# A change to a kernel

A Trainium2 kernel in Tile. Each change is traced through the code before it is run; then its result is given, and at the end why.

## The inputs

From the reference program:

~~~python
kernel_name = 'mk_gps_d1_gnn_r16_01db31'
~~~

The reference program's inputs, by name, type and shape:

~~~text
x: float32 [3125, 256]
src: int32 [53125]
dst: int32 [53125]
edge_weight: float32 [53125]
L0_gnn_W: float32 [256, 256]
L0_gnn_b: float32 [256]
L0_mix_Wq: float32 [256, 256]
L0_mix_Wk: float32 [256, 256]
L0_mix_Wv: float32 [256, 256]
L0_mix_Wm: float32 [256, 256]
L0_mix_W1: float32 [512, 512]
L0_mix_W2: float32 [512, 256]
L0_mix_g1: float32 [256]
L0_mix_b1: float32 [256]
L0_mix_g2: float32 [256]
L0_mix_b2: float32 [256]
L0_ffn_gate_w: float32 [256, 16]
L0_ffn_gate_b: float32 [16]
L0_ffn_w1: float32 [16, 256, 512]
L0_ffn_w2: float32 [16, 256, 512]
L0_ffn_w3: float32 [16, 512, 256]
~~~

## The kernel

This version passes the check below. Parts that the changes do not touch are left out, as marked.

~~~python
from contextlib import ExitStack, nullcontext
import concourse.bass as bass
import concourse.tile as tile
from concourse import mybir
from concourse._compat import with_exitstack
from concourse.masks import make_identity
F32 = mybir.dt.float32
BF16 = mybir.dt.bfloat16
I32 = mybir.dt.int32
AF = mybir.ActivationFunctionType
ALU = mybir.AluOpType
AX = mybir.AxisListType
PSUM = bass.MemoryType.PSUM
DRAM = bass.MemoryType.DRAM
N = 3125
C = 256
E = 53125
P = 128
V = 125
NT = N // V
H = 8
D = C // H
NE = 16
F = 512
BS = 256
LANES = 128
NB = (2 * N + NE * (BS - 1)) // BS
NL = NB * BS // LANES
SURE = 32
EJ = E // V
GN = 5
NG = N // GN
GC = NG // V
WIN = 128
PARTS = ((0, 8), (8, 16), (16, NT))
RND = 12582912.0
ATT_EPS = 1e-6
LN_EPS = 1e-5
GROUP = 4
@with_exitstack
def tile_gps_layer(ctx: ExitStack, tc: tile.TileContext, a: dict, out: bass.AP):
    nc = tc.nc
    const = ctx.enter_context(tc.tile_pool(name="const", bufs=1))
    small = ctx.enter_context(tc.tile_pool(name="small", bufs=4))
    dram = ctx.enter_context(tc.tile_pool(name="dram", bufs=1, space=DRAM))
    xn_d = dram.tile([NT * P, C], F32, name="xn_d")
    y_d = dram.tile([NT * P, C], F32, name="y_d")
    first_d = dram.tile([NG, 1], I32, name="first_d")
    adj_d = [dram.tile([P, 25, t1 - t0, P], F32, name=f"adj_d{i}") for i, (t0, t1) in enumerate(PARTS)]
    def row_bcast(src, n, name):
        t = const.tile([P, n], F32, name=name)
        nc.scalar.dma_start(t, bass.AP(tensor=src.tensor, offset=src.offset, ap=[[0, P], [1, n]]))
        return t
    def rsqrt(var, n):
        v = small.tile([P, NT], F32, name="rs_v")[:, :n]
        hv = small.tile([P, NT], F32, name="rs_h")[:, :n]
        bits = small.tile([P, NT], I32, name="rs_b")[:, :n]
        y = small.tile([P, NT], F32, name="rs_y")[:, :n]
        s = small.tile([P, NT], F32, name="rs_s")[:, :n]
        nc.vector.tensor_scalar(v, var, LN_EPS, None, op0=ALU.add)
        nc.vector.tensor_scalar(hv, v, -0.5, None, op0=ALU.mult)
        nc.vector.tensor_scalar(bits, v.bitcast(I32), 1, None, op0=ALU.logical_shift_right)
        nc.vector.tensor_scalar(y.bitcast(I32), bits, -1.0, float(0x5F3759DF), op0=ALU.mult, op1=ALU.add)
        for _ in range(3):
            nc.vector.tensor_tensor(s, y, y, op=ALU.mult)
            nc.vector.tensor_tensor(s, s, hv, op=ALU.mult)
            nc.vector.scalar_tensor_tensor(y, s, 1.5, y, op0=ALU.add, op1=ALU.mult)
        return y
    def stats(mv, src):
        st = small.tile([P, 6], F32, name="bn_st")
        nc.vector.bn_stats(st, src)
        nc.vector.bn_aggr(mv, st)
    def rounded(to, src, by, shift):
        nc.vector.tensor_scalar(to, src, 1.0 / by, -shift / by, op0=ALU.mult, op1=ALU.add)
        nc.vector.tensor_scalar(to, to, RND, RND, op0=ALU.add, op1=ALU.subtract)
    def placed(node, pool, shape, name):
        hi = pool.tile(shape, F32, name=f"{name}_a")
        rounded(hi, node, 125.0, 62.0)
        r = pool.tile(shape, F32, name=f"{name}_r")
        nc.vector.scalar_tensor_tensor(r, hi, -125.0, node, op0=ALU.mult, op1=ALU.add)
        t = pool.tile(shape, F32, name=f"{name}_t")
        rounded(t, r, 5.0, 2.0)
        nc.vector.scalar_tensor_tensor(r, t, -5.0, r, op0=ALU.mult, op1=ALU.add)
        row = pool.tile(shape, F32, name=f"{name}_p")
        nc.vector.scalar_tensor_tensor(row, r, 25.0, hi, op0=ALU.mult, op1=ALU.add)
        return t, r, row
    ident = const.tile([128, 128], F32, name="ident")
    make_identity(nc, ident)
    x_all = const.tile([P, NT, C], F32, name="x_all")
    iota_p = const.tile([128, P], F32, name="iota_p")
    nc.gpsimd.iota(iota_p, pattern=[[1, P]], base=0, channel_multiplier=0, allow_small_or_imprecise_dtypes=True)
    ones = const.tile([P, P], F32, name="ones")
    nc.gpsimd.memset(ones, 1.0)
    before = const.tile([V, V], F32, name="before")
    nc.gpsimd.affine_select(out=before, in_=ones[:V, :V], pattern=[[1, V]], compare_op=ALU.is_gt, fill=0.0,
                            base=0, channel_multiplier=-1)
    key_q = const.tile([128, GC, V], F32, name="key_q")
    key_l = const.tile([128, GC, V], F32, name="key_l")
    key_w = const.tile([128, GC, V], F32, name="key_w")
    loops = const.tile([1, 1], I32, name="loops")
    logits = const.tile([P, NT, NE], F32, name="logits")
    mv_g = const.tile([P, NT, 2], F32, name="mv_g")
    from_i = const.tile([LANES, NL], I32, name="from_i")
    to_i = const.tile([LANES, NL], I32, name="to_i")
    share = const.tile([LANES, NL], F32, name="share")
    eid = const.tile([1, NB], I32, name="eid")
    n_blk = const.tile([1, 1], I32, name="n_blk")
# ... lines 108 to 110 left out
    w_first = first.enter_context(tc.tile_pool(name="w_first", bufs=1))
    dst_sb = w_first.tile([V, EJ], I32, name="dst_sb")
# ... lines 113 to 115 left out
    wcat = w_first.tile([128, 2, 3 * C], F32, name="wcat")
    for i, name in enumerate(("gnn_WT", "Wk", "Wv")):
        nc.scalar.dma_start(wcat[:, :, i * C : (i + 1) * C], a[name].rearrange("(k p) o -> p k o", p=128))
    wq = w_first.tile([128, 2, C], F32, name="wq")
    nc.scalar.dma_start(wq, a["Wq"].rearrange("(k p) o -> p k o", p=128))
    wm = w_first.tile([128, 2, C], F32, name="wm")
    nc.scalar.dma_start(wm, a["Wm"].rearrange("(k p) o -> p k o", p=128))
    w1 = w_first.tile([128, 4, F], F32, name="w1")
    nc.scalar.dma_start(w1, a["W1"].rearrange("(k p) o -> p k o", p=128))
    w2 = w_first.tile([128, 4, C], F32, name="w2")
    nc.scalar.dma_start(w2, a["W2"].rearrange("(k p) o -> p k o", p=128))
    g1 = const.tile([128, 2], F32, name="g1")
    nc.scalar.dma_start(g1, a["g1"])
    b1 = const.tile([128, 2], F32, name="b1")
# ... lines 130 to 134 left out
    gate_w = const.tile([128, 2, NE], F32, name="gate_w")
    nc.scalar.dma_start(gate_w, a["gate_w"].rearrange("(k p) e -> p k e", p=128))
    cb = const.tile([P, C], F32, name="cb")
    nc.vector.tensor_tensor(cb, b2, gnn_b, op=ALU.add)
    xnT = w_first.tile([128, 2, NT * P], F32, name="xnT")
    y_all = w_first.tile([P, NT, C], F32, name="y_all")
    kvz = w_first.tile([128, 2, 132], F32, name="kvz")
    work = first.enter_context(tc.tile_pool(name="work", bufs=3))
    ps = ExitStack()
    adj_ps = ps.enter_context(tc.tile_pool(name="adj_ps", bufs=2, space=PSUM))
    a_ps = ps.enter_context(tc.tile_pool(name="a_ps", bufs=2, space=PSUM))
    kv = ExitStack()
    kv_ps = kv.enter_context(tc.tile_pool(name="kv_ps", bufs=1, space=PSUM))
    with tc.tile_pool(name="prep", bufs=1) as prep:
        thr = prep.tile([V, GC], F32, name="thr")
        nc.gpsimd.iota(thr, pattern=[[GN * V, GC]], base=0, channel_multiplier=GN,
                       allow_small_or_imprecise_dtypes=True)
        heads = prep.tile([V, V], F32, name="heads")
        d0 = prep.tile([V, 1], F32, name="d0")
        nc.vector.tensor_copy(d0, dst_sb[:, 0:1])
        nc.vector.tensor_scalar(heads, ident[:V, :V], d0, None, op0=ALU.mult)
        ph = adj_ps.tile([128, 4, P], F32, name="pa")[:V, 0, :V]
        nc.tensor.matmul(ph, lhsT=ones[:V, :V], rhs=heads, start=True, stop=True)
        cmp_h = prep.tile([V, GC, V], F32, name="cmp_h")
        row_f = prep.tile([V, GC], F32, name="row_f")
        shape = [V, GC, V]
# ... lines 161 to 164 left out
        row_i = prep.tile([V, GC], I32, name="row_i")
        nc.vector.tensor_copy(row_i, row_f)
        rows = prep.tile([V, GC, EJ], I32, name="rows")
# ... lines 168 to 171 left out
        cmp_r = prep.tile([V, GC, EJ], BF16, name="cmp_r")
        start_f = prep.tile([V, GC], F32, name="start_f")
        shape = [V, GC, EJ]
        nc.vector.tensor_tensor(cmp_r, rows, thr[:, :, None].to_broadcast(shape), op=ALU.is_lt)
        nc.vector.tensor_reduce(start_f, cmp_r, AX.X, ALU.add)
        nc.vector.scalar_tensor_tensor(start_f, row_f, float(EJ), start_f, op0=ALU.mult, op1=ALU.add)
        nc.vector.tensor_scalar(start_f, start_f, float(E - WIN), None, op0=ALU.min)
        start_i = prep.tile([V, GC], I32, name="start_i")
        nc.vector.tensor_copy(start_i, start_f)
        nc.sync.dma_start(first_d.rearrange("(i r) o -> r (i o)", r=V), start_i)
        win = prep.tile([V, GC, WIN, 3], I32, name="win")
# ... lines 183 to 186 left out
        shape = [V, GC, WIN]
        src_f = prep.tile(shape, F32, name="src_f")
        nc.vector.tensor_copy(src_f, win[:, :, :, 0])
        tile_s, _, row_s = placed(src_f, prep, shape, "src")
        dd = prep.tile(shape, F32, name="dd")
        nc.vector.tensor_tensor(dd, win[:, :, :, 1], thr[:, :, None].to_broadcast(shape), op=ALU.subtract)
        ok = prep.tile(shape, F32, name="ok")
        nc.vector.tensor_scalar(ok, dd, 0.0, None, op0=ALU.is_ge)
        nc.vector.scalar_tensor_tensor(ok, dd, float(GN - 1), ok, op0=ALU.is_le, op1=ALU.mult)
        key = prep.tile(shape, F32, name="key")
        nc.vector.scalar_tensor_tensor(key, tile_s, float(GN), dd, op0=ALU.mult, op1=ALU.add)
        nc.vector.scalar_tensor_tensor(key, key, 1.0, ok, op0=ALU.add, op1=ALU.mult)
        nc.vector.tensor_scalar(key, key, -1.0, None, op0=ALU.add)
        taken = prep.tile([V, 1], F32, name="taken")
        nc.vector.tensor_reduce(taken, ok.rearrange("p i e -> p (i e)"), AX.X, ALU.add)
        wgt = prep.tile(shape, F32, name="wgt")
        nc.vector.tensor_copy(wgt, win.bitcast(F32)[:, :, :, 2])
        for name, of, to in (("q", key, key_q), ("l", row_s, key_l), ("w", wgt, key_w)):
            for i0, n in ((0, 4), (4, 1)):
                pk = adj_ps.tile([128, 4, P], F32, name="pa")[:, :, :V]
# ... lines 207 to 209 left out
        pt = adj_ps.tile([128, 4, P], F32, name="pa")[0:1, 0, 0:1]
        nc.tensor.matmul(pt, lhsT=taken, rhs=ones[:V, 0:1], start=True, stop=True)
        missed = prep.tile([1, 1], F32, name="missed")
        nc.vector.tensor_scalar(missed, pt, float(E), float(EJ), op0=ALU.is_lt, op1=ALU.mult)
        nc.vector.tensor_copy(loops, missed)
    nbr = first.enter_context(tc.tile_pool(name="nbr", bufs=3))
    half = ExitStack()
    hot = half.enter_context(tc.tile_pool(name="hot", bufs=3))
    def adjacency(part, at, to):
        q, lo, w = (at(k.rearrange("p i r -> p (i r)")) for k in (key_q, key_l, key_w))
        n = q.shape[1]
        shape = [128, n, P]
        of = iota_p[:, None, :].to_broadcast(shape)
        hq = hot.tile([128, 4, P], F32, name="hq")
        nc.vector.tensor_tensor(hq[:, :n, :], of, q[:, :, None].to_broadcast(shape), op=ALU.is_equal)
        hl = hot.tile([128, 4, P], F32, name="hl")
        nc.vector.tensor_tensor(hl[:, :n, :], of, lo[:, :, None].to_broadcast(shape), op=ALU.is_equal)
        hw = hot.tile([128, 4, P], F32, name="hw")
        nc.gpsimd.tensor_tensor(hw[:, :n, :], hq[:, :n, :], w[:, :, None].to_broadcast(shape), op=ALU.mult)
        pa = adj_ps.tile([128, 4, P], F32, name="pa")
        for j in range(n):
            nc.tensor.matmul(pa[:, j, :], lhsT=hw[:, j, :], rhs=hl[:, j, :], start=True, stop=True)
        rows = hot.tile([128, 4, P], F32, name="adj")
# ... lines 233 to 235 left out
    for part, (t0, t1) in enumerate(PARTS):
# ... lines 237 to 245 left out
    def adjacencies(n):
        for _ in range(min(n, len(todo))):
            adjacency(*todo.pop(0))
    pkv = kv_ps.tile([128, 2, 129], F32, name="pkv")
    mv = w_first.tile([P, NT, 2], F32, name="mv")
    for t in range(NT):
# ... lines 252 to 257 left out
        xn = work.tile([P, C], F32, name="xn")
# ... lines 259 to 261 left out
        ptr = a_ps.tile([128, 2, P], F32, name="tok", bufs=3)
# ... lines 263 to 265 left out
        pyk = a_ps.tile([P, 2 * C], F32, name="big")
        pv = a_ps.tile([P, C], F32, name="tok", bufs=3)
# ... lines 268 to 273 left out
        v_sb = work.tile([P, 2, 129], F32, name="v_sb")
        nc.vector.memset(v_sb[:, :, 128:129], 1.0)
        nc.scalar.activation(v_sb[:, :, :128], pv.rearrange("p (c v) -> p c v", c=2), AF.Copy, scale=1.0 / N)
        ek = work.tile([P, C], F32, name="ek")
        nc.vector.tensor_scalar(ek, pyk[:, C:], 0.0, None, op0=ALU.min)
        nc.scalar.activation(ek, ek, AF.Exp)
        k_sb = work.tile([P, C], F32, name="k_sb")
# ... lines 281 to 284 left out
        nc.gpsimd.tensor_tensor(xn, xn, cb, op=ALU.add)
# ... lines 286 to 293 left out
    sel = loop.enter_context(tc.tile_pool(name="sel", bufs=1))
    at_f = const.tile([V, 1], F32, name="at_f")
    nc.gpsimd.iota(at_f, pattern=[[0, 1]], base=0, channel_multiplier=1, allow_small_or_imprecise_dtypes=True)
    n_loops = nc.values_load(loops[0:1, 0:1], min_val=0, max_val=EJ)
    with tc.For_i(0, n_loops, 1) as it:
        r = sel.tile([V, 3], I32, name="r")
        nc.sync.dma_start(r, a["edges"][bass.ds(it * V, V), :])
        dst_f = sel.tile([V, 1], F32, name="l_dst")
        nc.vector.tensor_copy(dst_f, r[:, 1:2])
        grp = sel.tile([V, 1], F32, name="l_grp")
        rounded(grp, dst_f, 5.0, 2.0)
        grp_i = sel.tile([V, 1], I32, name="l_grp_i")
        nc.vector.tensor_copy(grp_i, grp)
        at_i = sel.tile([V, 1], I32, name="l_at")
        nc.gpsimd.indirect_dma_start(out=at_i, out_offset=None, in_=first_d[:, :],
                                     in_offset=bass.IndirectOffsetOnAxis(ap=grp_i[:, 0:1], axis=0))
        past = sel.tile([V, 1], F32, name="l_past")
        nc.vector.tensor_tensor(past, at_f, at_i, op=ALU.subtract)
        nc.vector.tensor_scalar(at_f, at_f, float(V), None, op0=ALU.add)
        took = sel.tile([V, 1], F32, name="l_took")
        nc.vector.tensor_scalar(took, past, 0.0, None, op0=ALU.is_ge)
        nc.vector.scalar_tensor_tensor(took, past, float(WIN), took, op0=ALU.is_lt, op1=ALU.mult)
# ... lines 316 to 318 left out
        nc.vector.scalar_tensor_tensor(t_d, t_d, float(P), p_d, op0=ALU.mult, op1=ALU.add)
        row_d = sel.tile([V, 1], I32, name="l_row")
        nc.vector.tensor_copy(row_d, t_d)
        g = sel.tile([V, C], F32, name="l_g")
        nc.gpsimd.indirect_dma_start(out=g, out_offset=None, in_=y_d[:, :],
                                     in_offset=bass.IndirectOffsetOnAxis(ap=row_d[:, 0:1], axis=0))
        src1 = sel.tile([V, 1], F32, name="l_src")
# ... lines 326 to 328 left out
        for t in range(NT):
            one = sel.tile([V, P], F32, name="l_one")
            nc.vector.tensor_scalar(one, iota_p[:V, :], p_s, took, op0=ALU.is_equal, op1=ALU.mult)
            pg = a_ps.tile([P, C], F32, name="tok", bufs=3)
# ... lines 333 to 337 left out
    b_ps = ps.enter_context(tc.tile_pool(name="b_ps", bufs=1, space=PSUM))
    mix = half.enter_context(tc.tile_pool(name="mix", bufs=2))
    def neighbours(part, t):
        t0, t1 = PARTS[part]
        size = 125 * (t1 - t0) * P
        rows = nbr.tile([P, NT - PARTS[-1][0], P], F32, name="nbr")[:, : t1 - t0, :]
        flat = adj_d[part].rearrange("q a t l -> (q a t l)")[t * size : t * size + P * (t1 - t0) * P]
        nc.sync.dma_start(rows, flat.rearrange("(p t l) -> p t l", p=P, l=P))
        return rows
    def messages(part, t, n):
        t0, t1 = PARTS[part]
        pb = b_ps.tile([P, 2, C], F32, name="pb")
        for i in range(n):
            rows = neighbours(part, t + i)
            for k in range(t0, t1):
                nc.tensor.matmul(pb[:, i, :], lhsT=rows[:, k - t0, :], rhs=y_all[:, k, :],
                                 start=(k == t0 and i == 0), stop=(k == t1 - 1), skip_group_check=True)
        nc.vector.tensor_tensor(x_all[:, t : t + n, :], x_all[:, t : t + n, :], pb[:, :n, :], op=ALU.add)
    early = [(part, t, min(2, NT - t)) for part in range(len(PARTS) - 1) for t in range(0, NT, 2)]
    def mixer(t0, nt):
        w = nt * P
        c0 = t0 * P
        qT = mix.tile([128, 2, GROUP * P], F32, name="qT")
        for c in range(2):
            pq = a_ps.tile([128, 512], F32, name="big")
# ... lines 363 to 365 left out
            eq = mix.tile([128, GROUP * P], F32, name="eq")
# ... lines 367 to 369 left out
        mv = small.tile([P, GROUP, 2], F32, name="mv_m")
        mw = mix.tile([P, GROUP, C], F32, name="mw")
        for i in range(nt):
            cols = slice(i * P, (i + 1) * P)
            pm = a_ps.tile([P, 2, 132], F32, name="tok", bufs=3)
            for c in range(2):
                nc.tensor.matmul(pm[:, c, :], lhsT=qT[:, c, cols], rhs=kvz[:, c, :], start=True, stop=True)
            z = small.tile([P, H], F32, name="z")
# ... lines 378 to 380 left out
            msg = work.tile([P, C], F32, name="msg")
# ... lines 382 to 388 left out
            ptr = a_ps.tile([128, 2, P], F32, name="tok", bufs=3)
            for k in range(2):
                nc.tensor.transpose(ptr[:, k, :], msg[:, k * 128 : (k + 1) * 128], ident)
            msgT = work.tile([128, 2, P], F32, name="msgT")
            nc.scalar.copy(msgT, ptr)
            pw = a_ps.tile([P, C], F32, name="tok", bufs=3)
# ... lines 395 to 399 left out
        mT = mix.tile([128, 2, GROUP * P], F32, name="mT", bufs=1)
        for i in range(nt):
            nc.vector.tensor_scalar(mw[:, i, :], mw[:, i, :], mv[:, i, 0:1], rstd[:, i : i + 1],
                                    op0=ALU.subtract, op1=ALU.mult)
            ptr = a_ps.tile([128, 2, P], F32, name="tok", bufs=3)
# ... lines 405 to 409 left out
        hT = mix.tile([128, 4, GROUP * P], F32, name="hT", bufs=1)
        for j in range(4):
            ph = a_ps.tile([128, 512], F32, name="big")
# ... lines 413 to 417 left out
        mv2 = small.tile([P, GROUP, 2], F32, name="mv_m2")
        hw = mix.tile([P, GROUP, C], F32, name="mw")
        for i in range(nt):
            po = a_ps.tile([P, C], F32, name="tok", bufs=3)
# ... lines 422 to 442 left out
    dense = ExitStack()
    d_ps = dense.enter_context(tc.tile_pool(name="d_ps", bufs=3, space=PSUM))
    g_ps = dense.enter_context(tc.tile_pool(name="g_ps", bufs=2, space=PSUM))
    def last_messages(t):
        part = len(PARTS) - 1
        t0, t1 = PARTS[part]
        rows = neighbours(part, t)
        pg = d_ps.tile([P, C], F32, name="pg")
        for k in range(t0, t1):
            nc.tensor.matmul(pg, lhsT=rows[:, k - t0, :], rhs=y_all[:, k, :], start=(k == t0), stop=(k == t1 - 1))
        nc.vector.tensor_tensor(x_all[:, t, :], x_all[:, t, :], pg, op=ALU.add)
        stats(mv_g[:, t, :], x_all[:, t, :])
        nc.scalar.dma_start(out[t * P : (t + 1) * P, :], x_all[:, t, :])
    def gate(t0, n):
        rstd = rsqrt(mv_g[:, t0 : t0 + n, 1], n)
        for t in range(t0, t0 + n):
            xn = work.tile([P, C], F32, name="xn")
            nc.vector.tensor_scalar(xn, x_all[:, t, :], mv_g[:, t, 0:1], rstd[:, t - t0 : t - t0 + 1],
                                    op0=ALU.subtract, op1=ALU.mult)
            nc.sync.dma_start(xn_d[t * P : (t + 1) * P, :], xn)
            ptr = g_ps.tile([128, 2, P], F32, name="ptr")
            for k in range(2):
                nc.tensor.transpose(ptr[:, k, :], xn[:, k * 128 : (k + 1) * 128], ident)
            xT = work.tile([128, 2, P], F32, name="msgT")
            nc.scalar.copy(xT, ptr)
            pl = g_ps.tile([P, NE], F32, name="pl")
            for k in range(2):
                nc.tensor.matmul(pl, lhsT=xT[:, k, :], rhs=gate_w[:, k, :], start=(k == 0), stop=(k == 1))
            nc.vector.tensor_tensor(logits[:, t, :], pl, gate_b, op=ALU.add)
    done = 0
    for t in range(NT):
        last_messages(t)
        if t - done >= 5:
            gate(done, 5)
            done += 5
    gate(done, NT - done)
    dense.close()
    first.close()
    ew = ctx.enter_context(tc.tile_pool(name="ew", bufs=6))
    with tc.tile_pool(name="route", bufs=1) as route, tc.tile_pool(name="r_work", bufs=3) as r_work, tc.tile_pool(
        name="r_ps", bufs=1, space=PSUM
    ) as r_ps:
        full = [V, NT, NE]
        def over_e(t):
            return t[:, :, None].to_broadcast(full)
        def over_t(t):
            return t[:, None, :].to_broadcast(full)
        def top(name):
            return route.tile([V, NT], F32, name=name)
        prb = route.tile(full, F32, name="prb")
        tmp = route.tile(full, F32, name="tmp")
        m = top("m")
        nc.vector.tensor_reduce(m, logits[:V], AX.X, ALU.max)
        nc.vector.tensor_tensor(prb, logits[:V], over_e(m), op=ALU.subtract)
        nc.scalar.activation(prb, prb, AF.Exp)
        nc.vector.tensor_reduce(m, prb, AX.X, ALU.add)
        nc.vector.reciprocal(m, m)
        nc.vector.tensor_tensor(prb, prb, over_e(m), op=ALU.mult)
        rev = route.tile([V, NE], F32, name="rev")
        nc.gpsimd.iota(rev, pattern=[[-1, NE]], base=NE, channel_multiplier=0, allow_small_or_imprecise_dtypes=True)
        hot, val = [], []
        for i in range(2):
            v = top(f"val{i}")
            nc.vector.tensor_reduce(v, prb, AX.X, ALU.max)
            nc.vector.tensor_tensor(tmp, prb, over_e(v), op=ALU.is_equal)
            nc.vector.tensor_tensor(tmp, tmp, over_t(rev), op=ALU.mult)
            r = top(f"idx{i}")
            nc.vector.tensor_reduce(r, tmp, AX.X, ALU.max)
            o = route.tile(full, F32, name=f"hot{i}")
            nc.vector.tensor_tensor(o, over_t(rev), over_e(r), op=ALU.is_equal)
            if i == 0:
                nc.vector.scalar_tensor_tensor(prb, o, -2.0, prb, op0=ALU.mult, op1=ALU.add)
            hot.append(o)
            val.append(v)
        s = top("sum")
        nc.vector.tensor_tensor(s, val[0], val[1], op=ALU.add)
        nc.vector.reciprocal(s, s)
        prob = route.tile([V, NT, 2], F32, name="prob")
        for i in range(2):
            nc.vector.tensor_tensor(prob[:, :, i], val[i], s, op=ALU.mult)
        both = route.tile(full, F32, name="both")
        nc.vector.tensor_tensor(both, hot[0], hot[1], op=ALU.add)
        both_f = both.rearrange("p t e -> p (t e)")
        p_in = r_ps.tile(full, F32, name="p_in")
        nc.tensor.matmul(p_in.rearrange("p t e -> p (t e)"), lhsT=before, rhs=both_f, start=True, stop=True)
        p_all = r_ps.tile(full, F32, name="p_all")
        nc.tensor.matmul(p_all.rearrange("p t e -> p (t e)"), lhsT=ones[:V, :V], rhs=both_f, start=True, stop=True)
        cum = route.tile([V, NT + 1, NE], F32, name="cum")
        nc.vector.memset(cum[:, 0, :], 0.0)
        for t in range(NT):
            nc.vector.tensor_tensor(cum[:, t + 1, :], cum[:, t, :], p_all[:, t, :], op=ALU.add)
        cnt_i = route.tile([V, NE], I32, name="cnt_i")
        nc.vector.tensor_scalar(cnt_i, cum[:, NT, :], float(BS - 1), None, op0=ALU.add)
        blk_i = route.tile([V, NE], I32, name="blk_i")
        nc.vector.tensor_scalar(blk_i, cnt_i, 8, None, op0=ALU.logical_shift_right)
        blk = route.tile([V, NE + 1], F32, name="blk")
        nc.vector.memset(blk[:, 0:1], 0.0)
        for e in range(NE):
            nc.vector.tensor_tensor(blk[:, e + 1 : e + 2], blk[:, e : e + 1], blk_i[:, e : e + 1], op=ALU.add)
        b_id = route.tile([1, NB], F32, name="b_id")
        nc.gpsimd.iota(b_id, pattern=[[1, NB]], base=0, channel_multiplier=0, allow_small_or_imprecise_dtypes=True)
        past = route.tile([1, NB, NE], F32, name="past")
        nc.vector.tensor_tensor(past, b_id[:, :, None].to_broadcast([1, NB, NE]),
                                blk[0:1, None, 1:].to_broadcast([1, NB, NE]), op=ALU.is_ge)
        eid_f = route.tile([1, NB], F32, name="eid_f")
        nc.vector.tensor_reduce(eid_f, past, AX.X, ALU.add)
        nc.vector.tensor_scalar(eid, eid_f, float(NE - 1), None, op0=ALU.min)
        nc.vector.tensor_copy(n_blk, blk[0:1, NE:])
        base = route.tile([V, NE], F32, name="base")
        nc.vector.tensor_scalar(base, blk[:, :NE], float(BS), None, op0=ALU.mult)
        place = route.tile(full, F32, name="place")
        nc.vector.tensor_tensor(place, p_in, cum[:, :NT, :], op=ALU.add)
        nc.vector.tensor_tensor(place, place, over_t(base), op=ALU.add)
        pos_f = route.tile([V, NT, 2], F32, name="pos_f")
        for i in range(2):
            nc.vector.tensor_tensor(tmp, place, hot[i], op=ALU.mult)
            nc.vector.tensor_reduce(pos_f[:, :, i], tmp, AX.X, ALU.add)
        pos = route.tile([V, NT, 2], I32, name="pos")
        nc.vector.tensor_copy(pos, pos_f)
        blk_of = route.tile([V, NT, 2], I32, name="blk_of")
        nc.vector.tensor_scalar(blk_of, pos, 7, None, op0=ALU.logical_shift_right)
        blk_f = route.tile([V, NT, 2], F32, name="blk_f")
        nc.vector.tensor_copy(blk_f, blk_of)
        nc.vector.scalar_tensor_tensor(pos_f, blk_f, float(-LANES), pos_f, op0=ALU.mult, op1=ALU.add)
        lane_i = route.tile([V, LANES], F32, name="lane_i")
        nc.gpsimd.iota(lane_i, pattern=[[1, LANES]], base=0, channel_multiplier=0, allow_small_or_imprecise_dtypes=True)
        row_1 = route.tile([V, NT], F32, name="row_1")
        nc.gpsimd.iota(row_1, pattern=[[P, NT]], base=1, channel_multiplier=1, allow_small_or_imprecise_dtypes=True)
        places = r_ps.tile([LANES, 2, NL], F32, name="places")
        n_at, at_once = 0, 5
        for t in range(0, NT, at_once):
            shape = [V, at_once * 2, LANES]
            lane = r_work.tile(shape, F32, name="lane", bufs=2)
            nc.vector.tensor_tensor(
                lane, lane_i[:, None, :].to_broadcast(shape),
                pos_f.rearrange("p t i -> p (t i)")[:, t * 2 : (t + at_once) * 2, None].to_broadcast(shape),
                op=ALU.is_equal)
            shape = [V, at_once * 2, NL]
            at_b = r_work.tile(shape, F32, name="at_b", bufs=2)
            nc.vector.tensor_tensor(
                at_b, lane_i[:, None, :NL].to_broadcast(shape),
                blk_f.rearrange("p t i -> p (t i)")[:, t * 2 : (t + at_once) * 2, None].to_broadcast(shape),
                op=ALU.is_equal)
            both_b = r_work.tile([V, at_once * 2, 2, NL], F32, name="both_b", bufs=2)
            for i in range(2):
                shape = [V, at_once, NL]
                nc.gpsimd.tensor_tensor(both_b[:, i::2, 0, :], at_b[:, i::2, :],
                                        row_1[:, t : t + at_once, None].to_broadcast(shape), op=ALU.mult)
                nc.vector.tensor_tensor(both_b[:, i::2, 1, :], at_b[:, i::2, :],
                                        prob[:, t : t + at_once, i, None].to_broadcast(shape), op=ALU.mult)
            for i in range(at_once * 2):
                nc.tensor.matmul(places, lhsT=lane[:, i, :], rhs=both_b[:, i, :, :],
                                 start=(n_at == 0), stop=(n_at == 2 * NT - 1))
                n_at += 1
        nc.scalar.copy(share, places[:, 1, :])
        got = route.tile([LANES, NL], F32, name="got")
        nc.vector.tensor_copy(got, places[:, 0, :])
        nc.vector.tensor_scalar(from_i, got, -1.0, 0.0, op0=ALU.add, op1=ALU.max)
        spare = route.tile([LANES, 1], F32, name="spare")
        nc.gpsimd.iota(spare, pattern=[[0, 1]], base=NT * P + 1, channel_multiplier=1,
                       allow_small_or_imprecise_dtypes=True)
        empty = route.tile([LANES, NL], F32, name="empty")
        nc.vector.tensor_scalar(empty, got, 0.0, spare, op0=ALU.is_equal, op1=ALU.mult)
        nc.vector.scalar_tensor_tensor(to_i, got, -1.0, empty, op0=ALU.add, op1=ALU.add)
    with tc.tile_pool(name="ex", bufs=2) as ex, tc.tile_pool(name="e_ps", bufs=2, space=PSUM) as e_ps:
        def experts(b0, b1):
            loaded = None
            rows, weights, xTs, hids = {}, {}, {}, {}
            def fetch(b):
                nonlocal loaded
                xb = ex.tile([LANES, 2, C], F32, name="xb", bufs=4)
                for r in range(2):
                    at = from_i[:, 2 * b + r : 2 * b + r + 1]
                    nc.gpsimd.indirect_dma_start(out=xb[:, r, :], out_offset=None, in_=xn_d[:, :],
                                                 in_offset=bass.IndirectOffsetOnAxis(ap=at, axis=0))
                with tc.issue_after(loaded.ins) if loaded is not None else nullcontext():
                    e = nc.sync.value_load(eid[0:1, b : b + 1], min_val=0, max_val=NE - 1)
                wt = ew.tile([128, 3, 2 * F], F32, name="wt")
                loaded = nc.sync.dma_start(wt, a["w123"][bass.ds(e, 1)].rearrange("o p (w f) -> p (o w) f", w=3))
                weights[b], rows[b] = wt, xb
            def turn(b):
                xb = rows.pop(b)
                ptr = e_ps.tile([128, 2, BS], F32, name="ptr")
                for k in range(2):
                    for r in range(2):
                        nc.tensor.transpose(ptr[:, k, r * LANES : (r + 1) * LANES],
                                            xb[:, r, k * 128 : (k + 1) * 128], ident)
                xTs[b] = ex.tile([128, 2, BS], F32, name="xTb")
                nc.vector.tensor_copy(xTs[b], ptr)
            def up(b, half):
                pre = []
                for i in range(2):
                    p = e_ps.tile([128, 2, BS], F32, name=f"ph{i}")
# ... lines 636 to 641 left out
                if half == 0:
                    hids[b] = ex.tile([128, 4, BS], F32, name="hid")
# ... lines 644 to 646 left out
            def down(b):
                po = e_ps.tile([LANES, 2, C], F32, name="po")
                yb = ex.tile([LANES, 2, C], F32, name="yb")
                for r in range(2):
                    for k in range(4):
                        nc.tensor.matmul(po[:, r, :], lhsT=hids[b][:, k, r * LANES : (r + 1) * LANES],
                                         rhs=weights[b][:, 2, k * C : (k + 1) * C], start=(k == 0), stop=(k == 3))
                    at = 2 * b + r
                    nc.vector.tensor_scalar(yb[:, r, :], po[:, r, :], share[:, at : at + 1], None, op0=ALU.mult)
                    nc.gpsimd.indirect_dma_start(out=out[:, :],
                                                 out_offset=bass.IndirectOffsetOnAxis(ap=to_i[:, at : at + 1], axis=0),
                                                 in_=yb[:, r, :], in_offset=None, compute_op=ALU.add)
# ... lines 659 to 675 left out
def kernel(**inputs):
# ... lines 677 to 694 left out
    for name, v in given.items():
        v = np.ascontiguousarray(v)
        arrays[f"in_{name}"] = v
        aps[name] = nc.dram_tensor(f"in_{name}", v.shape, mybir.dt.from_np(v.dtype), kind="ExternalInput").ap()
    out = nc.dram_tensor("out", (NT * P + LANES, C), F32, kind="ExternalOutput").ap()
# ... lines 700 to 702 left out
    rows = r.results[0]["out"][: NT * P].reshape(NT, P, C)[:, :V]
    return rows.reshape(NT, 5, 25, C).transpose(2, 0, 1, 3).reshape(N, C)
~~~

## The check

Each version is built for the chip and then run in the instruction-level simulator with its race detector on. The run must end, and the outputs must be finite and agree with the reference within bounds. A version can fail by a data race, a semaphore race, a deadlock, NaN or inf, wrong values, a read of memory that it has not written, or a refusal by the build. The simulator fills memory that was never written with NaN and refuses most reads of bytes that still belong to an earlier tile. Tile gives a tile its slot at its first write; tiles of one tag take their slots in the order in which the code first writes them, while other ready work may be reordered; a deadlock over slots is found when the kernel is built.

## Change 1, to the kernel above

~~~diff
--- before.py
+++ after.py
@@ -33,6 +33,7 @@
 GC = NG // V
 WIN = 128
 PARTS = ((0, 8), (8, 16), (16, NT))
+XW = C + 1
 RND = 12582912.0
 ATT_EPS = 1e-6
 LN_EPS = 1e-5
@@ -43,7 +44,7 @@
     const = ctx.enter_context(tc.tile_pool(name="const", bufs=1))
     small = ctx.enter_context(tc.tile_pool(name="small", bufs=4))
     dram = ctx.enter_context(tc.tile_pool(name="dram", bufs=1, space=DRAM))
-    xn_d = dram.tile([NT * P, C], F32, name="xn_d")
+    xn_d = dram.tile([NT * P, 2, XW], F32, name="xn_d")
     y_d = dram.tile([NT * P, C], F32, name="y_d")
     first_d = dram.tile([NG, 1], I32, name="first_d")
     adj_d = [dram.tile([P, 25, t1 - t0, P], F32, name=f"adj_d{i}") for i, (t0, t1) in enumerate(PARTS)]
@@ -102,7 +103,6 @@
     mv_g = const.tile([P, NT, 2], F32, name="mv_g")
     from_i = const.tile([LANES, NL], I32, name="from_i")
     to_i = const.tile([LANES, NL], I32, name="to_i")
-    share = const.tile([LANES, NL], F32, name="share")
     eid = const.tile([1, NB], I32, name="eid")
     n_blk = const.tile([1, 1], I32, name="n_blk")
     nc.scalar.dma_start(out[NT * P :, :].rearrange("p (k c) -> p k c", k=2),
@@ -453,13 +453,95 @@
         nc.vector.tensor_tensor(x_all[:, t, :], x_all[:, t, :], pg, op=ALU.add)
         stats(mv_g[:, t, :], x_all[:, t, :])
         nc.scalar.dma_start(out[t * P : (t + 1) * P, :], x_all[:, t, :])
+    route = ctx.enter_context(tc.tile_pool(name="route", bufs=1, side="right"))
+    steps = ctx.enter_context(tc.tile_pool(name="steps", bufs=2, side="right"))
+    rev = route.tile([V, NE], F32, name="rev")
+    nc.gpsimd.iota(rev, pattern=[[-1, NE]], base=NE, channel_multiplier=0, allow_small_or_imprecise_dtypes=True)
+    before_h = route.tile([V, V], BF16, name="before_h")
+    nc.vector.tensor_copy(before_h, before)
+    ones_h = route.tile([V, V], BF16, name="ones_h")
+    nc.vector.tensor_copy(ones_h, ones[:V, :V])
+    for i in range(2):
+        nc.scalar.dma_start(xn_d.rearrange("(t p) i c -> p t i c", p=P)[V:, :, i, C:], ones[V:, :NT, None])
+    hot = route.tile([V, NT, 2, NE], F32, name="hot")
+    seen = route.tile([V, NT + 1, NE], BF16, name="seen")
+    nc.vector.memset(seen[:, 0, :], 0.0)
+    ahead = route.tile([V, NT, 2], F32, name="ahead")
+    lanes = route.tile([V, NT * 2, 2, LANES], BF16, name="lanes")
+    number = route.tile([V, NT, 2], I32, name="number")
+    nc.gpsimd.iota(number, pattern=[[2 * P, NT], [1, 2]], base=1, channel_multiplier=2)
+    part_i = route.tile([V, 2, NT * 2], I32, name="part_i")
+    flat = number.rearrange("p t i -> p (t i)")
+    nc.vector.tensor_scalar(part_i[:, 0, :], flat, -128, None, op0=ALU.bitwise_and)
+    nc.vector.tensor_scalar(part_i[:, 1, :], flat, 127, None, op0=ALU.bitwise_and)
+    parts = route.tile([V, 2, NT * 2], F32, name="parts")
+    nc.vector.tensor_copy(parts, part_i)
+    def routing(t0, n):
+        full = [V, n, NE]
+        tiles = slice(t0, t0 + n)
+        def over_e(t):
+            return t[:, :, None].to_broadcast(full)
+        def over_t(t):
+            return t[:, None, :].to_broadcast(full)
+        def step(name, shape=full, dt=F32):
+            return steps.tile([V, 5, *shape[2:]], dt, name=name)[:, :n]
+        prb, tmp, m = step("prb"), step("tmp"), step("m", [V, n])
+        nc.vector.tensor_reduce(m, logits[:V, tiles, :], AX.X, ALU.max)
+        nc.vector.tensor_tensor(prb, logits[:V, tiles, :], over_e(m), op=ALU.subtract)
+        nc.scalar.activation(prb, prb, AF.Exp)
+        nc.vector.tensor_reduce(m, prb, AX.X, ALU.add)
+        nc.vector.reciprocal(m, m)
+        nc.vector.tensor_tensor(prb, prb, over_e(m), op=ALU.mult)
+        val = step("val", [V, n, 2])
+        r = step("idx", [V, n])
+        for i in range(2):
+            nc.vector.tensor_reduce(val[:, :, i], prb, AX.X, ALU.max)
+            nc.vector.tensor_tensor(tmp, prb, over_e(val[:, :, i]), op=ALU.is_equal)
+            nc.vector.tensor_tensor(tmp, tmp, over_t(rev), op=ALU.mult)
+            nc.vector.tensor_reduce(r, tmp, AX.X, ALU.max)
+            nc.vector.tensor_tensor(hot[:, tiles, i, :], over_t(rev), over_e(r), op=ALU.is_equal)
+            if i == 0:
+                nc.vector.scalar_tensor_tensor(prb, hot[:, tiles, 0, :], -2.0, prb, op0=ALU.mult, op1=ALU.add)
+        both = step("both", dt=BF16)
+        nc.vector.tensor_tensor(both, hot[:, tiles, 0, :], hot[:, tiles, 1, :], op=ALU.add)
+        for i in range(n):
+            nc.vector.tensor_tensor(seen[:, t0 + i + 1, :], seen[:, t0 + i, :], both[:, i, :], op=ALU.add)
+        rank = r_ps.tile([V, 5, NE], F32, name="rank")[:, :n, :]
+        nc.tensor.matmul(rank, lhsT=before_h, rhs=both, start=True, stop=False)
+        nc.tensor.matmul(rank, lhsT=ones_h, rhs=seen[:, tiles, :], start=False, stop=True)
+        s = step("sum", [V, n])
+        nc.vector.tensor_tensor(s, val[:, :, 0], val[:, :, 1], op=ALU.add)
+        nc.vector.reciprocal(s, s)
+        nc.vector.tensor_tensor(val, val, s[:, :, None].to_broadcast([V, n, 2]), op=ALU.mult)
+        to = xn_d.rearrange("(t p) i c -> p t i c", p=P)
+        for i, queue in enumerate((nc.scalar, nc.sync)):
+            queue.dma_start(to[:V, tiles, i, C : C + 1], val[:, :, i : i + 1])
+        at = step("at", [V, n, 2])
+        for i in range(2):
+            nc.vector.tensor_tensor(tmp, rank, hot[:, tiles, i, :], op=ALU.mult)
+            nc.vector.tensor_reduce(at[:, :, i], tmp, AX.X, ALU.add)
+        at_i, up_i = step("at_i", [V, n, 2], I32), step("up_i", [V, n, 2], I32)
+        nc.vector.tensor_copy(at_i, at)
+        nc.vector.tensor_scalar(up_i, at_i, 7, None, op0=ALU.logical_shift_right)
+        nc.vector.tensor_copy(ahead[:, tiles, :], up_i)
+        nc.vector.scalar_tensor_tensor(at, ahead[:, tiles, :], float(-LANES), at, op0=ALU.mult, op1=ALU.add)
+        shape = [V, 2 * n, LANES]
+        one = steps.tile([V, 10, LANES], BF16, name="one")[:, : 2 * n, :]
+        nc.vector.tensor_tensor(one, iota_p[:V, None, :].to_broadcast(shape),
+                                at.rearrange("p t i -> p (t i)")[:, :, None].to_broadcast(shape), op=ALU.is_equal)
+        pair = slice(2 * t0, 2 * (t0 + n))
+        last = t0 + n == NT
+        for h in range(2):
+            engine = nc.vector if last and h else nc.gpsimd
+            engine.tensor_tensor(lanes[:, pair, h, :], one,
+                                 parts[:, h, pair, None].to_broadcast(shape), op=ALU.mult)
     def gate(t0, n):
         rstd = rsqrt(mv_g[:, t0 : t0 + n, 1], n)
         for t in range(t0, t0 + n):
             xn = work.tile([P, C], F32, name="xn")
             nc.vector.tensor_scalar(xn, x_all[:, t, :], mv_g[:, t, 0:1], rstd[:, t - t0 : t - t0 + 1],
                                     op0=ALU.subtract, op1=ALU.mult)
-            nc.sync.dma_start(xn_d[t * P : (t + 1) * P, :], xn)
+            nc.sync.dma_start(xn_d[t * P : (t + 1) * P, :, :C], xn[:, None, :].to_broadcast([P, 2, C]))
             ptr = g_ps.tile([128, 2, P], F32, name="ptr")
             for k in range(2):
                 nc.tensor.transpose(ptr[:, k, :], xn[:, k * 128 : (k + 1) * 128], ident)
@@ -469,151 +551,82 @@
             for k in range(2):
                 nc.tensor.matmul(pl, lhsT=xT[:, k, :], rhs=gate_w[:, k, :], start=(k == 0), stop=(k == 1))
             nc.vector.tensor_tensor(logits[:, t, :], pl, gate_b, op=ALU.add)
-    done = 0
+        routing(t0, n)
+    r_ps = dense.enter_context(tc.tile_pool(name="r_ps", bufs=1, space=PSUM))
+    batches = [(0, 5), (5, 5), (10, 5), (15, 5), (20, 3), (23, 2)]
     for t in range(NT):
         last_messages(t)
-        if t - done >= 5:
-            gate(done, 5)
-            done += 5
-    gate(done, NT - done)
+        if t == sum(batches[0]):
+            gate(*batches.pop(0))
+    gate(*batches.pop(0))
+    total = r_ps.tile([V, 5, NE], F32, name="rank")[:, 0, :]
+    nc.tensor.matmul(total, lhsT=ones_h, rhs=seen[:, NT, :], start=True, stop=True)
+    cnt_i = route.tile([V, NE], I32, name="cnt_i")
+    nc.vector.tensor_scalar(cnt_i, total, float(BS - 1), None, op0=ALU.add)
+    blk_i = route.tile([V, NE], I32, name="blk_i")
+    nc.vector.tensor_scalar(blk_i, cnt_i, 8, None, op0=ALU.logical_shift_right)
+    blk = route.tile([V, 5, 8 + NE], F32, name="blk")
+    nc.vector.memset(blk, 0.0)
+    nc.vector.tensor_copy(blk[:, 0, 8:], blk_i)
+    for i in range(4):
+        nc.vector.tensor_tensor(blk[:, i + 1, 8:], blk[:, i, 8:], blk[:, i, 8 - (1 << i) : 8 + NE - (1 << i)],
+                                op=ALU.add)
+    end = blk[:, 4, 8:]
+    base = route.tile([V, NE], F32, name="base")
+    nc.vector.scalar_tensor_tensor(base, blk[:, 0, 8:], -1.0, end, op0=ALU.mult, op1=ALU.add)
+    nc.vector.tensor_scalar(base, base, float(BS // LANES), None, op0=ALU.mult)
+    shape = [V, NT * 2, NE]
+    picked = route.tile(shape, F32, name="picked")
+    nc.vector.tensor_tensor(picked, hot.rearrange("p t i e -> p (t i) e"), base[:, None, :].to_broadcast(shape),
+                            op=ALU.mult)
+    col = route.tile([V, NT * 2], F32, name="col")
+    nc.vector.tensor_reduce(col, picked, AX.X, ALU.add)
+    nc.vector.tensor_tensor(col, col, ahead.rearrange("p t i -> p (t i)"), op=ALU.add)
+    places = d_ps.tile([P, C], F32, name="pg")[:, :NL]
+    at_once = 10
+    for j in range(0, NT * 2, at_once):
+        shape = [V, at_once, NL]
+        at_b = steps.tile(shape, BF16, name="at_b")
+        nc.vector.tensor_tensor(at_b, iota_p[:V, None, :NL].to_broadcast(shape),
+                                col[:, j : j + at_once, None].to_broadcast(shape), op=ALU.is_equal)
+        for i in range(j, j + at_once):
+            for h in range(2):
+                nc.tensor.matmul(places, lhsT=lanes[:, i, h, :], rhs=at_b[:, i - j, :],
+                                 start=(i == 0 and h == 0), stop=(i == NT * 2 - 1 and h == 1))
+        if j == 0:
+            b_id = route.tile([1, NB], F32, name="b_id")
+            nc.gpsimd.iota(b_id, pattern=[[1, NB]], base=0, channel_multiplier=0,
+                           allow_small_or_imprecise_dtypes=True)
+            shape = [1, NB, NE]
+            past = route.tile(shape, F32, name="past")
+            nc.vector.tensor_tensor(past, b_id[:, :, None].to_broadcast(shape), end[0:1, None, :].to_broadcast(shape),
+                                    op=ALU.is_ge)
+            eid_f = route.tile([1, NB], F32, name="eid_f")
+            nc.vector.tensor_reduce(eid_f, past, AX.X, ALU.add)
+            nc.vector.tensor_scalar(eid, eid_f, float(NE - 1), None, op0=ALU.min)
+            nc.vector.tensor_copy(n_blk, end[0:1, NE - 1 :])
+    nc.vector.tensor_scalar(from_i, places, -1.0, 0.0, op0=ALU.add, op1=ALU.max)
+    row_i = route.tile([LANES, NL], I32, name="row_i")
+    nc.vector.tensor_scalar(row_i, from_i, 1, None, op0=ALU.logical_shift_right)
+    spare = route.tile([LANES, 1], F32, name="spare")
+    nc.gpsimd.iota(spare, pattern=[[0, 1]], base=NT * P, channel_multiplier=1, allow_small_or_imprecise_dtypes=True)
+    empty = route.tile([LANES, NL], F32, name="empty")
+    nc.vector.tensor_scalar(empty, places, 0.0, spare, op0=ALU.is_equal, op1=ALU.mult)
+    nc.vector.tensor_tensor(to_i, row_i, empty, op=ALU.add)
     dense.close()
     first.close()
     ew = ctx.enter_context(tc.tile_pool(name="ew", bufs=6))
-    with tc.tile_pool(name="route", bufs=1) as route, tc.tile_pool(name="r_work", bufs=3) as r_work, tc.tile_pool(
-        name="r_ps", bufs=1, space=PSUM
-    ) as r_ps:
-        full = [V, NT, NE]
-        def over_e(t):
-            return t[:, :, None].to_broadcast(full)
-        def over_t(t):
-            return t[:, None, :].to_broadcast(full)
-        def top(name):
-            return route.tile([V, NT], F32, name=name)
-        prb = route.tile(full, F32, name="prb")
-        tmp = route.tile(full, F32, name="tmp")
-        m = top("m")
-        nc.vector.tensor_reduce(m, logits[:V], AX.X, ALU.max)
-        nc.vector.tensor_tensor(prb, logits[:V], over_e(m), op=ALU.subtract)
-        nc.scalar.activation(prb, prb, AF.Exp)
-        nc.vector.tensor_reduce(m, prb, AX.X, ALU.add)
-        nc.vector.reciprocal(m, m)
-        nc.vector.tensor_tensor(prb, prb, over_e(m), op=ALU.mult)
-        rev = route.tile([V, NE], F32, name="rev")
-        nc.gpsimd.iota(rev, pattern=[[-1, NE]], base=NE, channel_multiplier=0, allow_small_or_imprecise_dtypes=True)
-        hot, val = [], []
-        for i in range(2):
-            v = top(f"val{i}")
-            nc.vector.tensor_reduce(v, prb, AX.X, ALU.max)
-            nc.vector.tensor_tensor(tmp, prb, over_e(v), op=ALU.is_equal)
-            nc.vector.tensor_tensor(tmp, tmp, over_t(rev), op=ALU.mult)
-            r = top(f"idx{i}")
-            nc.vector.tensor_reduce(r, tmp, AX.X, ALU.max)
-            o = route.tile(full, F32, name=f"hot{i}")
-            nc.vector.tensor_tensor(o, over_t(rev), over_e(r), op=ALU.is_equal)
-            if i == 0:
-                nc.vector.scalar_tensor_tensor(prb, o, -2.0, prb, op0=ALU.mult, op1=ALU.add)
-            hot.append(o)
-            val.append(v)
-        s = top("sum")
-        nc.vector.tensor_tensor(s, val[0], val[1], op=ALU.add)
-        nc.vector.reciprocal(s, s)
-        prob = route.tile([V, NT, 2], F32, name="prob")
-        for i in range(2):
-            nc.vector.tensor_tensor(prob[:, :, i], val[i], s, op=ALU.mult)
-        both = route.tile(full, F32, name="both")
-        nc.vector.tensor_tensor(both, hot[0], hot[1], op=ALU.add)
-        both_f = both.rearrange("p t e -> p (t e)")
-        p_in = r_ps.tile(full, F32, name="p_in")
-        nc.tensor.matmul(p_in.rearrange("p t e -> p (t e)"), lhsT=before, rhs=both_f, start=True, stop=True)
-        p_all = r_ps.tile(full, F32, name="p_all")
-        nc.tensor.matmul(p_all.rearrange("p t e -> p (t e)"), lhsT=ones[:V, :V], rhs=both_f, start=True, stop=True)
-        cum = route.tile([V, NT + 1, NE], F32, name="cum")
-        nc.vector.memset(cum[:, 0, :], 0.0)
-        for t in range(NT):
-            nc.vector.tensor_tensor(cum[:, t + 1, :], cum[:, t, :], p_all[:, t, :], op=ALU.add)
-        cnt_i = route.tile([V, NE], I32, name="cnt_i")
-        nc.vector.tensor_scalar(cnt_i, cum[:, NT, :], float(BS - 1), None, op0=ALU.add)
-        blk_i = route.tile([V, NE], I32, name="blk_i")
-        nc.vector.tensor_scalar(blk_i, cnt_i, 8, None, op0=ALU.logical_shift_right)
-        blk = route.tile([V, NE + 1], F32, name="blk")
-        nc.vector.memset(blk[:, 0:1], 0.0)
-        for e in range(NE):
-            nc.vector.tensor_tensor(blk[:, e + 1 : e + 2], blk[:, e : e + 1], blk_i[:, e : e + 1], op=ALU.add)
-        b_id = route.tile([1, NB], F32, name="b_id")
-        nc.gpsimd.iota(b_id, pattern=[[1, NB]], base=0, channel_multiplier=0, allow_small_or_imprecise_dtypes=True)
-        past = route.tile([1, NB, NE], F32, name="past")
-        nc.vector.tensor_tensor(past, b_id[:, :, None].to_broadcast([1, NB, NE]),
-                                blk[0:1, None, 1:].to_broadcast([1, NB, NE]), op=ALU.is_ge)
-        eid_f = route.tile([1, NB], F32, name="eid_f")
-        nc.vector.tensor_reduce(eid_f, past, AX.X, ALU.add)
-        nc.vector.tensor_scalar(eid, eid_f, float(NE - 1), None, op0=ALU.min)
-        nc.vector.tensor_copy(n_blk, blk[0:1, NE:])
-        base = route.tile([V, NE], F32, name="base")
-        nc.vector.tensor_scalar(base, blk[:, :NE], float(BS), None, op0=ALU.mult)
-        place = route.tile(full, F32, name="place")
-        nc.vector.tensor_tensor(place, p_in, cum[:, :NT, :], op=ALU.add)
-        nc.vector.tensor_tensor(place, place, over_t(base), op=ALU.add)
-        pos_f = route.tile([V, NT, 2], F32, name="pos_f")
-        for i in range(2):
-            nc.vector.tensor_tensor(tmp, place, hot[i], op=ALU.mult)
-            nc.vector.tensor_reduce(pos_f[:, :, i], tmp, AX.X, ALU.add)
-        pos = route.tile([V, NT, 2], I32, name="pos")
-        nc.vector.tensor_copy(pos, pos_f)
-        blk_of = route.tile([V, NT, 2], I32, name="blk_of")
-        nc.vector.tensor_scalar(blk_of, pos, 7, None, op0=ALU.logical_shift_right)
-        blk_f = route.tile([V, NT, 2], F32, name="blk_f")
-        nc.vector.tensor_copy(blk_f, blk_of)
-        nc.vector.scalar_tensor_tensor(pos_f, blk_f, float(-LANES), pos_f, op0=ALU.mult, op1=ALU.add)
-        lane_i = route.tile([V, LANES], F32, name="lane_i")
-        nc.gpsimd.iota(lane_i, pattern=[[1, LANES]], base=0, channel_multiplier=0, allow_small_or_imprecise_dtypes=True)
-        row_1 = route.tile([V, NT], F32, name="row_1")
-        nc.gpsimd.iota(row_1, pattern=[[P, NT]], base=1, channel_multiplier=1, allow_small_or_imprecise_dtypes=True)
-        places = r_ps.tile([LANES, 2, NL], F32, name="places")
-        n_at, at_once = 0, 5
-        for t in range(0, NT, at_once):
-            shape = [V, at_once * 2, LANES]
-            lane = r_work.tile(shape, F32, name="lane", bufs=2)
-            nc.vector.tensor_tensor(
-                lane, lane_i[:, None, :].to_broadcast(shape),
-                pos_f.rearrange("p t i -> p (t i)")[:, t * 2 : (t + at_once) * 2, None].to_broadcast(shape),
-                op=ALU.is_equal)
-            shape = [V, at_once * 2, NL]
-            at_b = r_work.tile(shape, F32, name="at_b", bufs=2)
-            nc.vector.tensor_tensor(
-                at_b, lane_i[:, None, :NL].to_broadcast(shape),
-                blk_f.rearrange("p t i -> p (t i)")[:, t * 2 : (t + at_once) * 2, None].to_broadcast(shape),
-                op=ALU.is_equal)
-            both_b = r_work.tile([V, at_once * 2, 2, NL], F32, name="both_b", bufs=2)
-            for i in range(2):
-                shape = [V, at_once, NL]
-                nc.gpsimd.tensor_tensor(both_b[:, i::2, 0, :], at_b[:, i::2, :],
-                                        row_1[:, t : t + at_once, None].to_broadcast(shape), op=ALU.mult)
-                nc.vector.tensor_tensor(both_b[:, i::2, 1, :], at_b[:, i::2, :],
-                                        prob[:, t : t + at_once, i, None].to_broadcast(shape), op=ALU.mult)
-            for i in range(at_once * 2):
-                nc.tensor.matmul(places, lhsT=lane[:, i, :], rhs=both_b[:, i, :, :],
-                                 start=(n_at == 0), stop=(n_at == 2 * NT - 1))
-                n_at += 1
-        nc.scalar.copy(share, places[:, 1, :])
-        got = route.tile([LANES, NL], F32, name="got")
-        nc.vector.tensor_copy(got, places[:, 0, :])
-        nc.vector.tensor_scalar(from_i, got, -1.0, 0.0, op0=ALU.add, op1=ALU.max)
-        spare = route.tile([LANES, 1], F32, name="spare")
-        nc.gpsimd.iota(spare, pattern=[[0, 1]], base=NT * P + 1, channel_multiplier=1,
-                       allow_small_or_imprecise_dtypes=True)
-        empty = route.tile([LANES, NL], F32, name="empty")
-        nc.vector.tensor_scalar(empty, got, 0.0, spare, op0=ALU.is_equal, op1=ALU.mult)
-        nc.vector.scalar_tensor_tensor(to_i, got, -1.0, empty, op0=ALU.add, op1=ALU.add)
     with tc.tile_pool(name="ex", bufs=2) as ex, tc.tile_pool(name="e_ps", bufs=2, space=PSUM) as e_ps:
         def experts(b0, b1):
             loaded = None
             rows, weights, xTs, hids = {}, {}, {}, {}
             def fetch(b):
                 nonlocal loaded
-                xb = ex.tile([LANES, 2, C], F32, name="xb", bufs=4)
+                xb = ex.tile([LANES, 2, XW], F32, name="xb", bufs=4)
                 for r in range(2):
                     at = from_i[:, 2 * b + r : 2 * b + r + 1]
-                    nc.gpsimd.indirect_dma_start(out=xb[:, r, :], out_offset=None, in_=xn_d[:, :],
+                    nc.gpsimd.indirect_dma_start(out=xb[:, r, :], out_offset=None,
+                                                 in_=xn_d.rearrange("n i c -> (n i) c"),
                                                  in_offset=bass.IndirectOffsetOnAxis(ap=at, axis=0))
                 with tc.issue_after(loaded.ins) if loaded is not None else nullcontext():
                     e = nc.sync.value_load(eid[0:1, b : b + 1], min_val=0, max_val=NE - 1)
@@ -621,7 +634,7 @@
                 loaded = nc.sync.dma_start(wt, a["w123"][bass.ds(e, 1)].rearrange("o p (w f) -> p (o w) f", w=3))
                 weights[b], rows[b] = wt, xb
             def turn(b):
-                xb = rows.pop(b)
+                xb = rows[b]
                 ptr = e_ps.tile([128, 2, BS], F32, name="ptr")
                 for k in range(2):
                     for r in range(2):
@@ -652,7 +665,7 @@
                         nc.tensor.matmul(po[:, r, :], lhsT=hids[b][:, k, r * LANES : (r + 1) * LANES],
                                          rhs=weights[b][:, 2, k * C : (k + 1) * C], start=(k == 0), stop=(k == 3))
                     at = 2 * b + r
-                    nc.vector.tensor_scalar(yb[:, r, :], po[:, r, :], share[:, at : at + 1], None, op0=ALU.mult)
+                    nc.vector.tensor_scalar(yb[:, r, :], po[:, r, :], rows[b][:, r, C : C + 1], None, op0=ALU.mult)
                     nc.gpsimd.indirect_dma_start(out=out[:, :],
                                                  out_offset=bass.IndirectOffsetOnAxis(ap=to_i[:, at : at + 1], axis=0),
                                                  in_=yb[:, r, :], in_offset=None, compute_op=ALU.add)
~~~

### Trace

1. The diff, hunk by hunk.
 - `XW = C + 1` is 257, and `xn_d` becomes `[3200, 2, 257]` F32 in DRAM.
 - `share` leaves `const`.
 - New SBUF pools `route` (bufs=1) and `steps` (bufs=2), both `side="right"`, are entered on `ctx` after `last_messages`. They hold constants, `hot`, `seen`, `ahead`, `lanes`, `number`, `parts`.
 - `routing(t0, n)` does top-2, ranks and one-hots per batch, with PSUM tag `rank`.
 - `gate` writes each row twice and calls `routing`.
 - The driver uses six batches. Then come totals, the `blk` scan, `col`, `places` in a `pg` slot, and `from_i`, `row_i`, `to_i`.
 - `xb` grows to 257 columns and is gathered from the flattened `xn_d`. `turn` no longer pops, and `down` scales by column C.

2. Are all tiles covered once? The driver tests `t == sum(batches[0])`, so it fires at t=5, 10, 15, 20 and 23. At t=23 it runs gate(20,3), and tiles 20 to 22 are finished. At t=24 the head is (23,2), whose sum of 25 never matches. The trailing `gate(*batches.pop(0))` takes 23 and 24. The list ends empty.

3. PSUM banks: `d_ps` takes 3, `g_ps` has `ptr` and `pl` twice for 4, `r_ps` takes 1, total 8. Could the earlier `ps` pools still be open? `adj_ps` alone has 2 banks, and 7 + 2 would already exceed 8 in the passing version, so the `ps` stack is closed by then. `places` uses the existing tag `pg`, written after the 25 message tiles, with no new bank. `e_ps` opens after `dense.close()`.

4. SBUF. `lanes` is 50*2*128*2 = 25600 bytes, `hot` 3200, `picked` 3200, `past` 2560, `seen` 832, and the rest of `route` about 4 KB, so near 40 KB. `steps` per buffer has `one` 2560, `at_b` 1600, `prb` and `tmp` 640, `both` 160 and small ones, so about 10.5 KB for two. The sum is near 50 KB. The closed `half` pools had `hot` 4*2048*3 = 24576 and `mix` 8192+4096+8192+4096+8192 = 32768, together 57344. These coexisted with all of `first`, so the new pools fit where they stood. `half` sits above `first`'s pools, and no printed line between `last_messages` and `first.close()` closes it, so its close comes earlier. In the expert phase, `ew` is 73728, printed `ex` tiles about 25 KB, `const` and `small` about 45 KB, plus 50 KB: near 194 KB, below 208 KiB.

5. Name reuse: `hot` is rebound from the pool to a tensor, and `adjacency` closes over `hot`. Its pool is closed by then and no later printed call uses `adjacency`. `r_ps` is bound before the first `gate` call, so the closure in `routing` finds it.

6. Routing values. `rank` starts with `before_h` by `both`, then adds `ones_h` by `seen[:, tiles, :]` with start=False, same region and one group. `seen[t]` is the per-partition sum of tiles before t: slot 0 is memset, slot t0+i+1 is written from t0+i. Its values are at most 25, exact in BF16. For batch (5,5) the rows read are 5 to 9, and row 5 came from the first batch. `before` has 1 where the column exceeds the partition, so this is the exclusive rank. The sum is FP32.

7. Lane encoding. `number` = 1 + 256t + 2p + i, at most 6394. BF16 would lose 6394, so is it split? `-128` masking leaves at most 49*128 = 6272, exact in BF16, and the low part is at most 127, exact. The two `h` matmuls add them in FP32. Each occupied (lane, column) gets exactly one assignment, because rank mod 128, rank//128 and the expert base identify it. The group starts at i=0, h=0 and stops at i=49, h=1. `pair` slices reach 0..49 over the six batches. Gpsimd touches only SBUF here.

8. The scan: shifts 1, 2, 4, 8 read `blk[:, i, 7:23]`, `6:22`, `4:20` and `0:16`, with eight zero columns in front set by `nc.vector.memset(blk, 0.0)`. That is an inclusive prefix over 16. `base` is end minus own blocks, times 2. NB = 10330//256 = 40 and NL = 80, so `iota_p[:V, None, :NL]` covers every column. `past` counts ends not above b, as the old `blk[0:1, None, 1:]` did, and `n_blk` is `end[0:1, 15:]`, shape [1,1].

9. Indices. `from_i` = number - 1 = 2*row + i, at most 6393, within 6400 flattened rows. Since `"n i c -> (n i) c"` has strides 514 and 257, it merges. `row_i` shifts back to row. An empty slot has places 0, so `from_i` 0 and `row_i` 0; does the destination shift by one? `spare` now starts at NT*P, not NT*P+1, matching the dropped -1. The top is 3327 in 3328 rows.

10. Who writes the bytes gathered? Columns :C of both copies come from the `gate` DMA, whose source repeats and destination does not. Column C on partitions :125 comes from the two `val` DMAs, issued after the in-place normalisation of `val`. Partitions 125..127 come from the two `ones[V:, :NT, None]` DMAs of shape [3,25,1]. All of `xn_d` is written. The gather names the same DRAM tile, so Tile adds waits for all these writers, including those on the scalar queue. The Trainium skill says that completion, not queue order, orders DMAs.

11. Step tiles: `prb[:, :n]` and the rest are written over the slice before it is read, also at n=3 and n=2. `val` keeps its slot until both DMAs end. With tag `rank` on one buffer, the next batch waits for the `tmp` multiplies, which need nothing from it.

12. Expert slots: `xb` now lives until `down(b)`, with bufs=4. Can a fetch four ahead deadlock? Part of the `experts` driver is left out. `down(b)` needs `xb(b)`, `hid(b)`, `wt(b)` and PSUM, none produced by a later fetch, so no cycle appears; a delayed fetch only loses overlap. `rows[b]` is still present when `down` reads it. An empty slot reads row 0's finite weight, lands in a spare row, and the host drops it.

13. Operands: `down` has a PSUM input and an SBUF `[128,1]` F32 scalar. `total` is read by vector into I32. The masks act on I32, and matmuls pair BF16 with BF16. The BF16 add into `seen` is an elementwise add of small integers, not a reduction.

14. Weighing: no step leaves a fault. The riskiest new access is the gather of column C, closed by the `val` and `ones` DMAs on the tracked `xn_d`. Residual risk sits in the longer `xb` lifetime with the driver unseen and in the BF16 build checks. The forecast is a pass.

Verdict before the run: it passes the check (chance of passing: 80 in 100).

### Result

The version passed the check. It also gave the right result on a Trainium2 chip.

## Why change 1 passed

A near version produced NaN or inf:

~~~text
NonfiniteError: xn_d_63 has 384 nan elements, 1.153846153846154% of the runs that the gather moves
~~~

From that version to this one:

~~~diff
--- before.py
+++ after.py
@@ -34,5 +34,5 @@
 WIN = 128
 PARTS = ((0, 8), (8, 16), (16, NT))
-XW = C + 4
+XW = C + 1
 RND = 12582912.0
 ATT_EPS = 1e-6
@@ -462,4 +462,6 @@
     ones_h = route.tile([V, V], BF16, name="ones_h")
     nc.vector.tensor_copy(ones_h, ones[:V, :V])
+    for i in range(2):
+        nc.scalar.dma_start(xn_d.rearrange("(t p) i c -> p t i c", p=P)[V:, :, i, C:], ones[V:, :NT, None])
     hot = route.tile([V, NT, 2, NE], F32, name="hot")
     seen = route.tile([V, NT + 1, NE], BF16, name="seen")
~~~

The easiest break was a gathered column nobody wrote. Each gather moves whole runs of `XW` floats from `xn_d.rearrange("n i c -> (n i) c")` into `xb`, so every column of a gathered run must have a writer. With `XW = C + 1` a run has 257 columns: `gate` writes `:C` of both copies, and the two `val` DMAs write `C : C + 1` for partitions below 125. `from_i` reaches only such rows: its greatest value is 6393, which is t=24, p=124, i=1, and an empty slot gives 0.

In the near version `XW = C + 4` made runs of 260 while the `val` DMA still wrote one column, leaving three unwritten. The message fits exactly: 384 = 128 × 3, and 384 of 128 × 260 = 33280 is 1.153846%. The deciding rule is in the message: the checker counts NaN over the runs that the gather moves, even though `turn` reads only the first 256 columns and `down` column `C`.

The `ones[V:, :NT, None]` DMAs fill column `C` of partitions 125 to 127, which no index reaches. The count has no room for those cells, so the run does not show that they are needed; the kernel without them at `XW = C + 1` was not run.

The trace in hindsight. The forecast was right. Step 10 decided it by asking who writes each gathered byte: `:C` from `gate`, column `C` from `val` and `ones`, which covers all 257 columns. Step 9 supports it with the index limit 6393.



Step 4 inferred the close of `half` from lines not printed, and step 12 argued slot safety with the `experts` driver partly left out. The pass settles both for this build, as well as the doubt over the BF16 build checks. The chip run separately showed a right result.

To carry over. When a gathered DRAM row is widened to carry an extra value, count the columns of the run and name a writer for each one, padding included, for every row the indices can reach; this check counts NaN in moved columns that no later instruction uses.
